# A change to a kernel

A Trainium2 kernel in raw Bass. Each change is traced through the code before it is run; then its result is given, and at the end why.

## The inputs

From the reference program:

~~~python
kernel_name = 'mk_perceiver_d2_seqx_r2_bd2e25'
~~~

The reference program's inputs, by name, type and shape:

~~~text
x: float32 [8, 64, 512]
ctx_768: float32 [8, 1601, 384]
mask_BxS_bf1: bool [8, 64]
mask_BxS2_bf1: bool [8, 1601]
L0_xattn_Wq: float32 [512, 512]
L0_xattn_Wk: float32 [384, 512]
L0_xattn_Wv: float32 [384, 512]
L0_xattn_Wout: float32 [512, 512]
L0_xattn_bout: float32 [512]
L0_attn_Wq: float32 [512, 512]
L0_attn_Wk: float32 [512, 512]
L0_attn_Wv: float32 [512, 512]
L0_ffn_router_weight: float32 [8, 512]
L0_ffn_router_bias: float32 [8]
L0_ffn_gate_up_proj: float32 [8, 512, 1024]
L0_ffn_gate_up_bias: float32 [8, 1024]
L0_ffn_down_proj: float32 [8, 512, 512]
L0_ffn_down_bias: float32 [8, 512]
L1_xattn_Wq: float32 [512, 128]
L1_xattn_Wk: float32 [384, 128]
L1_xattn_Wv: float32 [384, 512]
L1_xattn_W_film_in: float32 [512, 1024]
L1_xattn_b_film_in: float32 [1024]
L1_xattn_W_film_out: float32 [512, 1024]
L1_xattn_b_film_out: float32 [1024]
L1_xattn_g_norm_in: float32 [512]
L1_xattn_b_norm_in: float32 [512]
L1_xattn_g_norm_out: float32 [512]
L1_xattn_b_norm_out: float32 [512]
L1_xattn_g_ffn: float32 [512]
L1_xattn_b_ffn: float32 [512]
L1_xattn_W1: float32 [512, 2048]
L1_xattn_b1: float32 [2048]
L1_xattn_W2: float32 [2048, 512]
L1_xattn_b2: float32 [512]
L1_xattn_log_dt: float32 [512]
L1_xattn_A_re: float32 [512, 64]
L1_xattn_A_im: float32 [512, 64]
L1_xattn_C_re: float32 [512, 64]
L1_xattn_C_im: float32 [512, 64]
L1_xattn_D_skip: float32 [512]
L1_xattn_mod_gate: float32 []
L1_attn_Q: float32 [64, 512, 16]
L1_attn_K: float32 [64, 512, 16]
L1_attn_V: float32 [64, 512, 16]
L1_attn_W: float32 [512, 64, 16]
L1_ffn_W1: float32 [8, 512, 2048]
L1_ffn_b1: float32 [8, 2048]
L1_ffn_W2: float32 [8, 2048, 512]
L1_ffn_b2: float32 [8, 512]
L1_ffn_gate_W: float32 [512, 8]
L1_ffn_shared_W: float32 [512, 512]
L1_ffn_shared_b: float32 [512]
L1_ffn_gamma: float32 [512]
L1_ffn_beta: float32 [512]
~~~

## The kernel

This version passes the check below. Parts that the changes do not touch are left out, as marked.

~~~python
import math
from contextlib import ExitStack
import numpy as np
import concourse.bass as bass
from concourse import mybir
F32 = mybir.dt.float32
F32R = mybir.dt.float32r
U8 = mybir.dt.uint8
ALU = mybir.AluOpType
ACT = mybir.ActivationFunctionType
AXIS = mybir.AxisListType
P = 128
B, S, D = 8, 64, 512
# ... lines 14 to 16 left out
CTX, CD = 1601, 384
CC = CD // P
# ... lines 19 to 21 left out
PRIMED = 1
PAIR = 2
# ... lines 24 to 26 left out
class Core:
    def __init__(self, nc, ctx):
        self.nc, self.ctx = nc, ctx
    def sb(self, ctx, name, shape, dt=F32):
        return ctx.enter_context(self.nc.sbuf_tensor(name, list(shape), dt))
    def pb(self, ctx, name, shape, dt=F32):
# ... lines 33 to 41 left out
    def prime(engine, *semaphores):
        for semaphore in semaphores:
            engine.sem_inc(semaphore, PRIMED)
def bcast(v, parts=P):
    return v.partition_broadcast(parts)
def norm_stage(core, name, src, normed, normed_t, ident, gamma=None, beta=None, out=None):
    nc = core.nc
    with ExitStack() as ctx:
# ... lines 50 to 58 left out
        with nc.Block() as block:
            @block.vector
            def _(dve):
# ... lines 62 to 67 left out
                for t in range(TT):
                    nc.vector.tensor_scalar(normed[:, t, :], src[:, t, :], mv[:, t, 0:1], rstd[:, t:t + 1],
                                            ALU.subtract, ALU.mult).then_inc(normed_ready, 1)
# ... lines 71 to 74 left out
                if beta is not None:
                    for t in range(TT):
                        dve.wait_ge(normed_ready, TT + t + 1)
                        nc.vector.tensor_tensor(normed[:, t, :], normed[:, t, :], beta[:, :], ALU.add).then_inc(normed_ready, 1)
                if out is not None:
                    for t in range(TT):
                        dve.wait_ge(normed_ready, (steps - 1) * TT + t + 1)
                        nc.vector.tensor_tensor(out[:, t, :], out[:, t, :], normed[:, t, :], ALU.add)
# ... lines 83 to 89 left out
            if normed_t is not None:
# ... lines 91 to 98 left out
                def _(act):
                    for t in range(TT):
                        act.wait_ge(t_ready, t + 1)
                        nc.scalar.copy(normed_t[:, :, t * P:(t + 1) * P], tps[:, t, :, :])
def cross_attention_L0(core, normalise, x, xn, xt, k, ident, w):
    nc = core.nc
    H, DH = 8, 64
    PAIR = 2
    UNITS = PAIR * H // 2
    with ExitStack() as ctx:
        qp = core.sb(ctx, "x0_qp", [P, CC, H, TOK])
        with ExitStack() as c2:
# ... lines 111 to 121 left out
            with nc.Block() as block:
                @block.tensor
                def _(pe):
                    pe.wait_ge(wq_in, 32)
                    for m in range(KC):
                        for c in range(KC):
                            last = nc.tensor.matmul(ps[:, m, :], wq[:, c, m * P:(m + 1) * P], xt[:, c, :],
                                                    start=(c == 0), stop=(c == KC - 1))
                        last.then_inc(q_ready, 1)
                    for n in range(H * CC):
                        h, c = n // CC, n % CC
                        lo = (h % 2) * DH
                        pe.wait_ge(qt_ready, h // 2 + 1)
                        if n >= 4:
                            pe.wait_ge(qp_used, n - 3)
                        nc.tensor.matmul(ps[:, 4 + n % 4, :], wkt[lo:lo + DH, h // 2, c * P:(c + 1) * P],
                                         qt[lo:lo + DH, h // 2, :], start=True, stop=True).then_inc(qp_ready, 1)
                @block.scalar
                def _(act):
                    for m in range(KC):
                        act.wait_ge(q_ready, m + 1)
                        nc.scalar.mul(qt[:, m, :], ps[:, m, :], DH ** -0.5).then_inc(qt_ready, 1)
                    for n in range(H * CC):
                        act.wait_ge(qp_ready, n + 1)
                        nc.scalar.copy(qp[:, n % CC, n // CC, :], ps[:, 4 + n % 4, :]).then_inc(qp_used, 1)
        with ExitStack() as c2:
            EVEN = CTX + CTX % 2
            PIECE = CC * 512
            GR = -(-KT // 4)
            assert GR == -(-CTX // 512) == 4 and 4 * CD == PIECE
            groups = [(4 * g, min(KT, 4 * g + 4)) for g in range(GR)]
            columns = [(512 * n, min(512 * n + 512, CTX)) for n in range(GR)]
            PIECES = 2 * GR
            ROUNDS = B // PAIR
            PARTS = ((0, 0), (1, 0), (0, 1))
            cxt = core.sb(c2, "x0_cxt", [P, 2, CC, EVEN], F32R)
            cx = core.sb(c2, "x0_cx", [P, 2, KT, CD], F32R)
            stage = core.sb(c2, "x0_stage", [P, 2, PIECE])
            qs = core.sb(c2, "x0_qs", [P, 2, 2, CC, P], F32R)
            pr = core.sb(c2, "x0_pr", [P, CTX])
# ... lines 162 to 168 stand in the diff
            s_ps = core.pb(c2, "x0_s_ps", [P, 4 * 512])
            t_ps = core.pb(c2, "x0_t_ps", [P, 2, 512])
            o_ps = core.pb(c2, "x0_o_ps", [P, 512])
            ot_ps = core.pb(c2, "x0_ot_ps", [P, 512])
            in0, in1, in2, in3, pad_ready, high_ready, low_ready, qh_ready, qs_ready, s_ready, max_ready, exp_ready, inv_ready, \
                t_ready, pth_ready, pt_ready, o_ready, o_scaled, ot_ready, ot_stored = core.sems(
                    c2, "x0", "in0 in1 in2 in3 pad_ready high_ready low_ready qh_ready qs_ready s_ready max_ready exp_ready "
                    "inv_ready t_ready pth_ready pt_ready o_ready o_scaled ot_ready ot_stored")
            piece_in = (in0, in1, in2, in3)
            lent = x[:, :, :].rearrange("p t n -> p (t n)")
            slots = (lent[:, 0:PIECE], stage[:, 0, :], stage[:, 1, :], lent[:, PIECE:TT * D])
            def piece(n):
                if n < GR:
                    a, b = columns[n]
                    return (slots[n][:, 0:CC * (b - a)].rearrange("p (c n) -> p c n", c=CC), cxt[:, 0, :, a:b], cxt[:, 1, :, a:b])
                a, b = groups[n - GR]
                rows = P if b < KT else LAST
                return (slots[n - GR][0:rows, 0:(b - a) * CD].rearrange("p (t n) -> p t n", n=CD),
                        cx[0:rows, 0, a:b, :], cx[0:rows, 1, a:b, :])
            with nc.Block() as block:
                @block.sync
                def _(sp):
                    def load(b, n):
                        slot = piece(n)[0]
                        if n < GR:
                            lo, hi = columns[n]
                            sp.dma_start(slot, w["ctxT"][bass.ds(b, 1), :, lo:hi].rearrange("b (c p) n -> p (b c) n", p=P)
                                         ).then_inc(piece_in[n], 16)
                        else:
                            lo, hi = groups[n - GR]
                            source = w["ctx"][bass.ds(b, 1), lo * P:min(hi * P, CTX), :]
                            if hi < KT:
                                source = source.rearrange("b (t p) n -> p (b t) n", p=P)
                            else:
                                source = source.rearrange("b p n -> p b n")
                            sp.dma_start(slot, source).then_inc(piece_in[n - GR], 16)
                    for n in range(PIECES):
                        if n >= GR:
                            sp.wait_ge(low_ready, n - GR + 1)
                        load(0, n)
                        if n == GR - 1:
                            filters.load(sp)
                    with sp.Fori(0, B - 1) as b:
                        for n in range(PIECES):
                            sp.wait_ge(low_ready, b * PIECES + (PIECES + n - GR + 1))
                            load(b + 1, n)
                @block.gpsimd
                def _(pool):
                    nc.gpsimd.tensor_scalar(cxt[:, :, :, CTX:EVEN], ident[:, 0:2 * CC].rearrange("p (a c n) -> p a c n", a=2, n=1), 0.0, None,
                                            ALU.mult).then_inc(pad_ready, 1)
                    def low_parts(i, j, first):
                        for n in range(first, first + GR):
                            slot, high, low = piece(n)
                            pool.wait_ge(high_ready, (i * PAIR + j) * PIECES + n + 1)
                            nc.gpsimd.tensor_tensor(low, slot, high.bitcast(F32), ALU.subtract).then_inc(low_ready, 1)
                    low_parts(0, 0, 0)
                    with pool.Fori(0, ROUNDS) as i:
                        def queries(u):
                            j, r = u // 4, u % 4
# ... lines 228 to 237 stand in the diff
                        queries(2)
                        queries(3)
                        low_parts(i, 1, 0)
                        queries(4)
                        queries(5)
                        low_parts(i, 1, GR)
                        queries(6)
                        queries(7)
                        with pool.If(i < ROUNDS - 1):
                            low_parts(i, 2, 0)
                @block.tensor
                def _(pe):
                    core.prime(pe, s_ready, t_ready, o_ready)
                    pe.wait_ge(pad_ready, 1)
                    with pe.Fori(0, ROUNDS) as i:
                        def scores_and_turn(u):
                            if u == UNITS:
                                for g in range(GR):
                                    turn(u - 1, g)
                                return
                            j = u // 4
                            pe.wait_ge(qs_ready, i * UNITS + u + 1)
                            pe.wait_ge(exp_ready, i * UNITS + u + PRIMED)
                            for n, (a, b) in enumerate(columns):
                                if u % 4 == 0:
                                    pe.wait_ge(low_ready, (i * PAIR + j) * PIECES + n + 1)
                                b += b % 2
                                for m, (p, q) in enumerate(PARTS):
                                    for c in range(CC):
                                        last = nc.tensor.matmul(s_ps[:, a:b], qs[:, u % 2, p, c, :], cxt[:, q, c, a:b],
                                                                start=(m + c == 0), stop=(m + c == len(PARTS) + CC - 2))
                                if n == GR - 1:
                                    last.then_inc(s_ready, 1)
                                if u >= 1:
                                    turn(u - 1, n)
                        def turn(u, g):
                            a, b = groups[g]
                            if g == 0:
                                pe.wait_ge(exp_ready, i * UNITS + u + 1 + PRIMED)
                            pe.wait_ge(pt_ready, i * (UNITS * GR) + max(u * GR + g - 1, 0) + PRIMED)
                            for t in range(a, b):
                                rows = P if t < KT - 1 else LAST
                                last = nc.tensor.transpose(t_ps[0:rows, g % 2, (t - a) * P:(t - a + 1) * P],
                                                           pr[:, t * P:t * P + rows], ident[:, :])
                            last.then_inc(t_ready, 1)
                        def weigh(u):
                            j = u // 4
                            pe.wait_ge(o_scaled, i * UNITS + u + PRIMED)
                            for t in range(KT):
                                if t % 4 == 0:
                                    if u % 4 == 0:
                                        pe.wait_ge(low_ready, (i * PAIR + j) * PIECES + GR + t // 4 + 1)
                                    pe.wait_ge(pt_ready, i * (UNITS * GR) + u * GR + t // 4 + 1 + PRIMED)
                                rows = P if t < KT - 1 else LAST
                                for m, (p, q) in enumerate(PARTS):
                                    last = nc.tensor.matmul(o_ps[:, 0:CD], pt[0:rows, p, t, :], cx[0:rows, q, t, :],
                                                            start=(t + m == 0), stop=(t + m == KT - 1 + len(PARTS) - 1))
                            last.then_inc(o_ready, 1)
                        def turn_out(u):
                            pe.wait_ge(o_scaled, i * UNITS + u + 1 + PRIMED)
                            pe.wait_ge(ot_stored, i * UNITS + u + PRIMED)
                            for c in range(CC):
# ... lines 300 to 303 left out
                        for u in range(UNITS):
# ... lines 305 to 308 left out
                        turn_out(UNITS - 1)
                @block.vector
                def _(dve):
                    core.prime(dve, pt_ready, o_scaled, inv_ready)
                    dve.wait_ge(filters.dt_ready, 1)
                    with dve.Fori(0, ROUNDS) as i:
                        def row_max(u):
                            dve.wait_ge(s_ready, i * UNITS + u + 1 + PRIMED)
                            dve.wait_ge(exp_ready, i * UNITS + max(u - 1, 0) + PRIMED)
                            nc.vector.reduce_max(nmax[:, u % 2:u % 2 + 1], s_ps[:, 0:CTX], AXIS.X, negate=True).then_inc(max_ready, 1)
                        row_max(0)
                        for u in range(UNITS):
                            dve.wait_ge(exp_ready, i * UNITS + u + 1 + PRIMED)
                            nc.vector.reciprocal(inv[:, u % 2:u % 2 + 1], total[:, u % 2:u % 2 + 1]).then_inc(inv_ready, 1)
                            for g, (a, b) in enumerate(groups):
                                rows = P if b < KT else LAST
                                dve.wait_ge(pth_ready, i * (UNITS * GR) + u * GR + g + 1)
                                nc.vector.tensor_tensor(pt[0:rows, 1, a:b, :],
                                                        t_ps[0:rows, g % 2, 0:(b - a) * P].rearrange("p (t n) -> p t n", n=P),
                                                        pt[0:rows, 0, a:b, :].bitcast(F32), ALU.subtract).then_inc(pt_ready, 1)
                            if u + 1 < UNITS:
                                row_max(u + 1)
                            filters.vector_part(dve, i, u)
                            dve.wait_ge(o_ready, i * UNITS + u + 1 + PRIMED)
                            dve.wait_ge(inv_ready, i * UNITS + u + 1 + PRIMED)
                            if u >= 2:
                                dve.wait_ge(ot_ready, i * UNITS + u - 1)
# ... lines 336 to 338 left out
                def _(act):
                    core.prime(act, exp_ready, ot_stored)
                    filters.step_sizes(act)
                    def high_parts(i, j, first, last):
                        for n in range(first, last):
                            slot, high, _ = piece(n)
                            act.wait_ge(piece_in[n % GR], (i * PAIR + j) * 32 + (16 if n < GR else 32))
                            act.wait_ge(s_ready if n < GR else o_ready, i * UNITS + 4 * j + PRIMED)
                            nc.scalar.copy(high, slot).then_inc(high_ready, 1)
                    high_parts(0, 0, 0, GR)
                    with act.Fori(0, ROUNDS) as i:
                        def store_out(u):
                            j, r = u // 4, u % 4
                            act.wait_ge(ot_ready, i * UNITS + u + 1)
                            nc.scalar.copy(qp[:, :, 2 * r:2 * r + 2, bass.ds((i * PAIR + j) * S, S)],
                                           ot_ps[:, 0:CC * P].rearrange("p (c h s) -> p c h s", c=CC, h=2)).then_inc(ot_stored, 1)
                        def exponent(u):
                            act.wait_ge(max_ready, i * UNITS + u + 1)
                            act.wait_ge(inv_ready, i * UNITS + max(u - 1, 0) + PRIMED)
                            act.wait_ge(t_ready, (i * UNITS + u) * GR + PRIMED)
# ... lines 359 to 362 left out
                        for u in range(UNITS):
                            for g, (a, b) in enumerate(groups):
                                rows = P if b < KT else LAST
                                act.wait_ge(t_ready, i * (UNITS * GR) + u * GR + g + 1 + PRIMED)
                                act.wait_ge(o_ready, i * UNITS + u + PRIMED)
                                nc.scalar.copy(pt[0:rows, 0, a:b, :],
# ... lines 369 to 372 left out
                            if u + 1 < UNITS:
# ... lines 374 to 376 left out
                            if u == UNITS - 2:
# ... lines 378 to 384 left out
                        store_out(UNITS - 1)
        with ExitStack() as c2:
            wv = core.sb(c2, "x0_wv", [P, CC, D])
# ... lines 388 to 393 left out
            with nc.Block() as block:
# ... lines 395 to 401 left out
                def _(pe):
                    pe.wait_ge(wv_in, 16)
                    for m in range(KC):
                        for h in (2 * m, 2 * m + 1):
                            lo = (h % 2) * DH
                            for c in range(CC):
                                last = nc.tensor.matmul(a_ps[lo:lo + DH, m, :], wv[:, c, h * DH:(h + 1) * DH], qp[:, c, h, :],
                                                        start=(c == 0), stop=(c == CC - 1))
# ... lines 410 to 419 left out
                def _(act):
                    for m in range(KC):
                        act.wait_ge(a_ready, m + 1)
                        nc.scalar.copy(at[:, m, :], a_ps[:, m, :]).then_inc(at_ready, 1)
                @block.vector
                def _(dve):
                    dve.wait_ge(x_in, 32)
                    for t in range(TT):
                        nc.vector.tensor_tensor(x[:, t, :], x[:, t, :], bout[:, :], ALU.add).then_inc(xb_ready, 1)
                    for t in range(TT):
                        dve.wait_ge(y_ready, t + 1)
                        dve.wait_ge(xb_ready, t + 1)
                        nc.vector.tensor_tensor(x[:, t, :], x[:, t, :], y_ps[:, t, :], ALU.add)
def self_attention_L0(core, normalise, x, xt, ident, w):
    nc = core.nc
    HALF = KC // 2
    with ExitStack() as ctx:
# ... lines 437 to 463 left out
        with nc.Block() as block:
# ... lines 465 to 495 left out
            def _(dve):
                dve.wait_ge(in_tab, 48)
                for a in range(2):
# ... lines 499 to 504 left out
                    nc.vector.tensor_tensor(rot[:, a, 0:HALF, :], tmp[:, 0, :, :], tmp[:, 1, :, :], ALU.subtract).then_inc(rot_ready, 1)
                    nc.vector.tensor_tensor(rot[:, a, HALF:KC, :], tmp[:, 2, :, :], tmp[:, 3, :, :], ALU.add).then_inc(rot_ready, 1)
                for t in range(TT):
                    dve.wait_ge(s_ready, t + 1)
                    nc.vector.scalar_tensor_tensor(pr[:, t, :], r_ps[:, t, 0:P], D ** -0.5, mask[:, :],
                                                   ALU.mult, ALU.add).then_inc(sm_ready, 1)
# ... lines 511 to 519 left out
                for t in range(TT):
                    dve.wait_ge(y_ready, t + 1)
                    nc.vector.tensor_tensor(x[:, t, :], x[:, t, :], r_ps[:, t, :], ALU.add)
            @block.scalar
            def _(act):
                for t in range(TT):
                    act.wait_ge(v_ready, t + 1)
                    nc.scalar.copy(v[:, t, :], r_ps[:, t, :]).then_inc(vs_ready, 1)
# ... lines 528 to 531 left out
                for t in range(TT):
                    act.wait_ge(t_ready, t + 1)
                    nc.scalar.copy(pt[:, t, :], qk_ps[:, t, 0:P]).then_inc(pt_ready, 1)
# ... lines 535 to 539 left out
        self.before = core.sb(ctx, f"{name}_before", [P, P])
# ... lines 541 to 546 left out
def route(core, name, normed_t, weights, normalise, chosen, ident):
# ... lines 548 to 551 left out
    wr, br, before, bias, w_in, before_in = weights.wr, weights.br, weights.before, weights.bias, weights.w_in, weights.before_in
    KEPT, FILL, TAKEN = 2, -1.0, -2.0
    with ExitStack() as ctx:
# ... lines 555 to 567 left out
        with nc.Block() as block:
# ... lines 569 to 594 left out
            def _(act):
# ... lines 596 to 600 left out
                nc.scalar.copy(gate_t[:, :], g_ps[0:E, :])
            @block.vector
            def _(dve):
                done = [0]
                def step(instruction):
                    done[0] += 1
                    instruction.then_inc(steps, 1)
                def sync():
                    dve.wait_ge(steps, done[0])
# ... lines 610 to 613 left out
                if bias is not None:
                    step(nc.vector.tensor_tensor(sc[:, :, 0:E], logits, br[:, :].unsqueeze(1).broadcast_to([P, TT, E]), ALU.add))
# ... lines 616 to 630 left out
                step(nc.vector.tensor_tensor(red[:, 3, :], rep[:, :, 0], rep[:, :, 1], ALU.add))
# ... lines 632 to 638 left out
                nc.vector.tensor_scalar(away[:, :, :], picked[:, :, :], -NOWHERE, NOWHERE, ALU.mult, ALU.add).then_inc(away_ready, 1)
                dve.wait_ge(away_ready, 1)
                dve.wait_ge(n_ready, 1)
                nc.vector.tensor_tensor(slot[:, :, :], n_ps[:, 0:TT * E].rearrange("p (t e) -> p t e", e=E), away[:, :, :], ALU.add)
# ... lines 643 to 678 left out
def experts(core, name, normed, free, acc, chosen, weights, hidden, gated):
# ... lines 680 to 692 left out
    with ExitStack() as ctx:
# ... lines 694 to 728 left out
        with nc.Block() as block:
# ... lines 730 to 740 left out
            def _(pe):
# ... lines 742 to 747 left out
                core.prime(pe, t_ready, hot_ready, back_ready)
# ... lines 749 to 758 left out
                def each_turn(i, j, k, t):
                    pe.wait_ge(hot_ready, t + 1 + PRIMED)
                    pe.wait_ge(back_ready, t + PRIMED)
# ... lines 762 to 805 left out
            def _(dve):
                V = nc.vector
                def each_round(i, t):
                    dve.wait_ge(hot_ready, t + PRIMED)
                    for n, source in enumerate((slot, gate)):
                        V.tensor_copy(g2[:, n, :, :], source[:, :, bass.ds(i * PAIR, PAIR)].rearrange("p t e -> p e t")).then_inc(g2_ready, 1)
# ... lines 812 to 814 left out
                def take(t):
# ... lines 816 to 818 left out
                    V.scalar_tensor_tensor(y[:, 1, :], y_ps[:, :], gs[:, 0:1], y[:, 0, :].bitcast(F32), ALU.mult,
                                           ALU.subtract).then_inc(y_ready, 1)
# ... lines 821 to 823 left out
                def each_turn(i, j, k, t):
                    dve.wait_ge(t_ready, t + PRIMED)
# ... lines 826 to 834 left out
                    if gated:
                        for g in range(NG):
                            done = (t * NG + g) * STEPS
                            dve.wait_ge(up_ready, t * NG + g + 1)
                            for n in range(PER):
                                c = g * PER + n
                                V.tensor_scalar(tmp[:, 0, n, :], u_ps[:, g % 2, n, :], b1[:, j, c:c + 1], LIMIT,
                                                ALU.add, ALU.min).then_inc(parts, 1)
                            for n in range(PER):
                                c = g * PER + n
                                V.tensor_scalar(tmp[:, 1, n, :], u_ps[:, g % 2, PER + n, :], b1[:, j, HC + c:HC + c + 1], LIMIT,
                                                ALU.add, ALU.min).then_inc(parts, 1)
                            dve.wait_ge(parts, done + 2 * PER)
                            V.tensor_scalar(tmp[:, 2, :, :], tmp[:, 1, :, :], -LIMIT, 1.0, ALU.max, ALU.add).then_inc(parts, 1)
# ... lines 849 to 856 left out
                    dve.wait_ge(t_ready, t + 1 + PRIMED)
# ... lines 858 to 860 left out
                V.tensor_tensor(rows[:, 1, :, :], normed[:, :, :], rows[:, 0, :, :].bitcast(F32), ALU.subtract).then_inc(rows_ready, 1)
# ... lines 862 to 866 left out
                for r in range(TT):
                    V.tensor_tensor(acc[:, r, :], acc[:, r, :], a_ps[:, r, :], ALU.add)
# ... lines 869 to 896 left out
def moe_L1(core, normalise, x, xn, xt, ident, w):
    nc = core.nc
    with ExitStack() as ctx:
# ... lines 900 to 912 left out
        with ExitStack() as c2:
            s_ps = core.pb(c2, "m1_s_ps", [P, TT, 512])
            s_ready, b_ready, g_ready = core.sems(c2, "m1", "s_ready b_ready g_ready")
            with nc.Block() as block:
# ... lines 917 to 925 left out
                def _(dve):
                    dve.wait_ge(w_in, 64)
                    for t in range(TT):
                        dve.wait_ge(s_ready, t + 1)
                        nc.vector.tensor_tensor(acc[:, t, :], s_ps[:, t, :], rows[:, 0, :], ALU.add).then_inc(b_ready, 1)
# ... lines 931 to 941 left out
def self_attention_L1(core, normalise, x, xt, ident, w):
    nc = core.nc
    H, DH = 16, 64
# ... lines 945 to 950 left out
    with ExitStack() as ctx:
# ... lines 952 to 964 left out
        with nc.Block() as block:
            @block.sync
            def _(sp):
# ... lines 968 to 972 left out
                sp.dma_start(mask[:, :, :], w["mask_L1"].unsqueeze(1).broadcast_to([P, G, P])).then_inc(in_m, 16)
# ... lines 974 to 976 left out
        with nc.Block() as block:
# ... lines 978 to 1048 left out
            def _(act):
                for n in range(0, 2 * HC + 2 * TT):
                    act.wait_ge(p_ready, n + 1)
                    if n < 2 * HC:
                        nc.scalar.copy(qk[:, n // HC, n % HC, :], ps[:, n % 8, :]).then_inc(p_used, 1)
                    else:
                        m = n - 2 * HC
                        nc.scalar.copy(v[:, m // 2, (m % 2) * 512:(m % 2 + 1) * 512], ps[:, n % 8, :]).then_inc(p_used, 1)
                for u in range(U + 2):
# ... lines 1058 to 1060 left out
                    if 1 <= u <= U:
# ... lines 1062 to 1064 left out
                        nc.scalar.copy(pt[:, (u - 1) % 2, :, :], ps[:, t_bank[(u - 1) % 2], :].rearrange("p (g n) -> p g n", g=G)
                                       ).then_inc(pt_ready, 1)
                    if u >= 2:
# ... lines 1068 to 1072 left out
                        nc.scalar.copy(yt[lo:lo + DH, t % 2, (g // 2) * G:(g // 2 + 1) * G, :],
                                       ps[lo:lo + DH, y_bank[(u - 2) % 2], :].rearrange("p (c n) -> p c n", c=G)).then_inc(yt_ready, 1)
            @block.vector
            def _(dve):
                def add(dve, t):
                    dve.wait_ge(z_ready, t + 1)
                    nc.vector.scalar_tensor_tensor(x[:, t, :], ps[:, z_bank, :], z_scale, x[:, t, :],
                                                   ALU.mult, ALU.add).then_inc(z_used, 1)
                dve.wait_ge(in_m, 32)
                for u in range(U):
# ... lines 1083 to 1086 left out
                    nc.vector.scalar_tensor_tensor(pr[:, k, :, :], ps[:, s_bank[k], :].rearrange("p (g n) -> p g n", g=G), q_scale,
                                                   mask[:, :, :], ALU.mult, ALU.add).then_inc(steps, 1)
# ... lines 1089 to 1091 left out
                    nc.vector.tensor_tensor(pr[:, k, :, :], pr[:, k, :, :], red[:, k, 0, :].unsqueeze(2).broadcast_to([P, G, P]),
                                            ALU.subtract).then_inc(steps, 1)
# ... lines 1094 to 1098 left out
                    nc.vector.tensor_tensor(pr[:, k, :, :], pr[:, k, :, :], red[:, k, 2, :].unsqueeze(2).broadcast_to([P, G, P]),
                                            ALU.mult).then_inc(norm_ready, 1)
                    if u >= NG + 2 and (u - 2) % NG == 0:
                        add(dve, (u - 2) // NG - 1)
                add(dve, TT - 1)
FREQ = 2 * S
def transforms():
    l = np.arange(S)[:, None]
    re = np.arange(S + 1)
    im = np.arange(1, S)
    ang = lambda k: 2 * np.pi * ((l * k) % FREQ) / FREQ
    spec = np.concatenate([np.cos(ang(re)), -np.sin(ang(im))], 1)
    swapped = np.concatenate([-np.sin(ang(re)), np.cos(ang(im))], 1)
    k_re = np.concatenate([np.cos(ang(re)), np.cos(ang(im))], 1)
    k_im = np.concatenate([np.sin(ang(re)), -np.sin(ang(im))], 1)
    weight = np.where((re == 0) | (re == S), 1.0, 2.0) / FREQ
    inverse = np.concatenate([np.cos(ang(re)) * weight, -np.sin(ang(im)) * 2.0 / FREQ], 1).T
    return {"dft_x": np.stack([spec, swapped]).astype(np.float32),
            "dft_k": np.stack([k_re, k_im]).astype(np.float32),
            "dft_inverse": inverse.astype(np.float32)}
class FilterTiles:
    N = 64
    STEP = 8
    R = S // STEP
    PARTS = 8
    QUARTER = R // 4
    def __init__(self, core, ctx, k, scratch, w):
        self.core, self.k, self.w = core, k, w
        N, R, STEP = self.N, self.R, self.STEP
        self.par = core.sb(ctx, "k_par", [P, 4, KC, N])
        self.dts = core.sb(ctx, "k_dts", [P, KC])
        self.cur = core.sb(ctx, "k_cur", [P, 4, N])
        self.dt = core.sb(ctx, "k_dt", [P, 1])
        self.dta = core.sb(ctx, "k_dta", [P, 2, N])
# ... lines 1133 to 1139 stand in the diff
            ctx, "k", "k_in dt_ready steps mag_ready angles_ready powers_ready")
    def load(self, sp):
        sp.dma_start(self.dts[:, :], self.w["L1_xattn_log_dt"]).then_inc(self.k_in, 16)
        for n, name in enumerate(("A_re", "A_im", "C_re", "C_im")):
            sp.dma_start(self.par[:, n, :, :], self.w[f"L1_xattn_{name}"].rearrange("(c p) n -> p c n", p=P)).then_inc(self.k_in, 16)
    def step_sizes(self, act):
        act.wait_ge(self.k_in, 80)
        self.core.nc.scalar.activation(self.dts[:, :], self.dts[:, :], ACT.Exp).then_inc(self.dt_ready, 1)
    def scalar_part(self, act, i, part):
        A = self.core.nc.scalar
        if part == 1:
            act.wait_ge(self.mag_ready, i + 1)
            A.activation(self.mag[:, :, :], self.mag[:, :, :], ACT.Exp).then_inc(self.powers_ready, 1)
        elif part == 3:
            act.wait_ge(self.angles_ready, i + 1)
            for n in range(2):
                A.activation(self.pw[:, 1 - n, :, :], self.ang[:, n, :, :], ACT.Sin).then_inc(self.powers_ready, 1)
    def vector_part(self, dve, i, part):
        V = self.core.nc.vector
        N, R, STEP, QUARTER = self.N, self.R, self.STEP, self.QUARTER
        ang, turns = self.ang[:, 0, :, :], self.ang[:, 1, :, :]
        mag, pw, sm, u, dta, cur = self.mag, self.pw, self.sm, self.u, self.dta, self.cur
        mult = [b for b in range(STEP)] + [STEP * a for a in range(R)]
        PI2_HI = 6.28125
        PI2_LO = 2 * PI - PI2_HI
        ROUND = 1.5 * 2 ** 23
        TOP = float(np.nextafter(np.float32(PI), np.float32(0)))
        done = [0]
        def step(instruction):
            done[0] += 1
            instruction.then_inc(self.steps, 1)
        def sync():
            dve.wait_ge(self.steps, done[0])
        def quarter(n):
            for part in range(2):
                ua = u[:, part, n * QUARTER:(n + 1) * QUARTER, :].unsqueeze(2).broadcast_to([P, QUARTER, STEP, N])
                wb = pw[:, part, 0:STEP, :].unsqueeze(1).broadcast_to([P, QUARTER, STEP, N])
                step(V.tensor_tensor(self.ang[:, part, :, :].rearrange("p (a b) n -> p a b n", b=STEP), ua, wb, ALU.mult))
            sync()
            step(V.tensor_tensor(ang, ang, turns, ALU.add))
# ... lines 1180 to 1194 left out
                step(V.tensor_scalar(ang[:, m, :], dta[:, 1, :], float(f), None, ALU.mult))
        elif part == 1:
            step(V.tensor_scalar(turns, ang, 1 / (2 * PI), ROUND, ALU.mult, ALU.add))
            sync()
            step(V.tensor_scalar(turns, turns, ROUND, None, ALU.subtract))
            sync()
            step(V.scalar_tensor_tensor(ang, turns, -PI2_HI, ang, ALU.mult, ALU.add))
            sync()
            step(V.scalar_tensor_tensor(ang, turns, -PI2_LO, ang, ALU.mult, ALU.add))
        elif part == 2:
            step(V.tensor_scalar(turns, ang, PI / 2, -2 * PI, ALU.is_gt, ALU.mult))
            sync()
            step(V.scalar_tensor_tensor(turns, ang, PI / 2, turns, ALU.add, ALU.add))
            sync()
            step(V.tensor_scalar(ang, ang, TOP, -TOP, ALU.min, ALU.max))
            V.tensor_scalar(turns, turns, TOP, -TOP, ALU.min, ALU.max).then_inc(self.angles_ready, 1)
        elif part == 4:
            dve.wait_ge(self.powers_ready, i * 3 + 3)
            for a in range(2):
                step(V.tensor_tensor(pw[:, a, :, :], pw[:, a, :, :], mag[:, :, :], ALU.mult))
            sync()
            are, aim, cre, cim = (cur[:, n, :] for n in range(4))
            er, ei = sm[:, 0, :], pw[:, 1, 1, :]
            step(V.tensor_scalar(er, pw[:, 0, 1, :], -1.0, None, ALU.add))
            sync()
            step(V.tensor_tensor(sm[:, 1, :], cre, er, ALU.mult))
            step(V.tensor_tensor(sm[:, 2, :], cim, ei, ALU.mult))
            step(V.tensor_tensor(sm[:, 3, :], cre, ei, ALU.mult))
            step(V.tensor_tensor(sm[:, 4, :], cim, er, ALU.mult))
            step(V.tensor_tensor(sm[:, 5, :], are, are, ALU.mult))
            step(V.tensor_tensor(sm[:, 6, :], aim, aim, ALU.mult))
            sync()
            step(V.tensor_tensor(sm[:, 1, :], sm[:, 1, :], sm[:, 2, :], ALU.subtract))
            step(V.tensor_tensor(sm[:, 3, :], sm[:, 3, :], sm[:, 4, :], ALU.add))
            step(V.tensor_tensor(sm[:, 5, :], sm[:, 5, :], sm[:, 6, :], ALU.add))
# ... lines 1230 to 1246 stand in the diff
            step(V.tensor_tensor(t0, di, pi8, ALU.mult))
            step(V.tensor_tensor(u[:, 1, :, :], dr, pi8, ALU.mult))
            step(V.tensor_tensor(t1, di, pr8, ALU.mult))
            sync()
            step(V.tensor_tensor(u[:, 0, :, :], u[:, 0, :, :], t0, ALU.subtract))
            step(V.scalar_tensor_tensor(u[:, 1, :, :], u[:, 1, :, :], -1.0, t1, ALU.mult, ALU.subtract))
            sync()
            quarter(0)
        elif part == 6:
            quarter(1)
            sync()
            quarter(2)
        elif part == 7:
            quarter(3)
            sync()
            step(V.tensor_copy(self.k[:, bass.ds(i, 1), :].rearrange("p c l -> p (c l)"), self.kt[:, :]))
        if done[0]:
            sync()
            dve.sem_clear(self.steps)
def filter_spectrum(core, k, spec_k, ident, w):
    nc = core.nc
    with ExitStack() as ctx:
        kt = core.sb(ctx, "k_rows", [S, D])
        dft = core.sb(ctx, "k_dft", [S, 2, FREQ])
        t_ps = core.pb(ctx, "k_t_ps", [P, 512])
        f_ps = core.pb(ctx, "k_f_ps", [P, 2, 512])
        dft_in, t_ready, kt_ready, f_ready = core.sems(ctx, "s", "dft_in t_ready kt_ready f_ready")
        with nc.Block() as block:
            @block.sync
            def _(sp):
                sp.dma_start(dft[:, :, :], w["dft_k"].rearrange("a l f -> l a f")).then_inc(dft_in, 16)
            @block.tensor
            def _(pe):
                for c in range(KC):
# ... lines 1281 to 1292 left out
            def _(act):
                act.wait_ge(f_ready, 1)
                nc.scalar.copy(spec_k[:, :, :], f_ps[:, :, :])
def cross_attention_L1(core, normalise, x, xn, xt, k, ident, w):
    with ExitStack() as ctx:
        ct = core.sb(ctx, "x1_ct", [P, CC, TOK])
# ... lines 1299 to 1302 left out
def top_attention(core, normalise, xt, ct, ident, w):
    nc = core.nc
    H, DH, TOP = 4, 32, 32
# ... lines 1306 to 1308 left out
    with ExitStack() as ctx:
        qp = core.sb(ctx, "x1_qp", [P, CC, H, TOK])
        with ExitStack() as c2:
# ... lines 1312 to 1322 left out
            with nc.Block() as block:
                @block.tensor
                def _(pe):
# ... lines 1326 to 1330 left out
                    for n in range(H * CC):
                        h, c = n // CC, n % CC
# ... lines 1333 to 1337 left out
                def _(act):
                    act.wait_ge(q_ready, 1)
                    nc.scalar.mul(qt[:, :], ps[:, 0, :], DH ** -0.5).then_inc(qt_ready, 1)
                    for n in range(H * CC):
                        act.wait_ge(qp_ready, n + 1)
                        nc.scalar.copy(qp[:, n % CC, n // CC, :], ps[:, 4 + n % 4, :]).then_inc(qp_used, 1)
        cx = core.sb(ctx, "x1_cx", [P, PAIR, KT, CD])
        cxt = core.sb(ctx, "x1_cxt", [P, PAIR, CC, CTX])
        mask8 = core.sb(ctx, "x1_mask8", [P, CTX], U8)
        mask = core.sb(ctx, "x1_mask", [P, CTX])
        qs = core.sb(ctx, "x1_qs", [P, HALVES, CC, P])
# ... lines 1349 to 1359 left out
        cx_in0, cx_in1, cxt_in0, cxt_in1, m_in, two_in, mask_ready, qs_ready, s_ready, sc_copied, sc_ready, steps, \
            max_ready, chosen, sum_ready, left_ready, inv_ready, p_ready, mean_ready, a_ready, at_ready, c_ready, ct_ready = core.sems(
                ctx, "x1", "cx_in0 cx_in1 cxt_in0 cxt_in1 m_in two_in mask_ready qs_ready s_ready sc_copied sc_ready steps "
# ... lines 1363 to 1372 left out
        with nc.Block() as block:
            @block.sync
            def _(sp):
                sp.dma_start(two[:, :], w["two_eyes"]).then_inc(two_in, 16)
                def load(b, j, i):
                    if i is not None or j:
                        sp.wait_ge(mask_ready, i * PAIR + (PAIR + j) if i is not None else j)
                    sp.dma_start(mask8[:, :], w["mask_ctx"][bass.ds(b, 1), :].broadcast_to([P, CTX])).then_inc(m_in, 16)
# ... lines 1381 to 1384 left out
                    if i is not None:
                        sp.wait_ge(c_ready, i * PAIR + (j + 1 + PRIMED))
# ... lines 1387 to 1398 left out
            def _(pe):
                core.prime(pe, c_ready, a_ready)
                def scores(i, j, r, very_first=False):
                    unit = (i * PAIR + j) * HALVES + r
                    pe.wait_ge(qs_ready, unit + 1)
# ... lines 1404 to 1407 left out
                    for n in range(4):
                        a, b = 512 * n, min(512 * n + 512, CTX)
                        for c in range(CC):
                            last = nc.tensor.matmul(s_ps[:, a:b], qs[:, r, c, :], cxt[:, j, c, a:b],
                                                    start=(c == 0), stop=(c == CC - 1))
                    last.then_inc(s_ready, 1)
                def mean_attention(i, j):
                    b = i * PAIR + j
                    pe.wait_ge(p_ready, (b + 1) * HALVES + PRIMED)
                    pe.wait_ge(mean_ready, (b + 1) * HALVES)
                    pe.wait_ge(at_ready, b * 3 + PRIMED)
# ... lines 1419 to 1424 left out
                def weigh(i, j):
                    b = i * PAIR + j
                    pe.wait_ge(at_ready, (b + 1) * 3 + PRIMED)
                    pe.wait_ge(cx_in[j], (i + 1) * 32)
                    pe.wait_ge(ct_ready, b + PRIMED)
                    for c in range(CC):
# ... lines 1431 to 1448 left out
            def _(act):
                core.prime(act, at_ready, ct_ready)
# ... lines 1451 to 1456 left out
                def copy_scores(i, j, r, reused=True):
                    b = i * PAIR + j
                    act.wait_ge(s_ready, b * HALVES + r + 1)
                    if reused:
                        act.wait_ge(a_ready, b - 1 + PRIMED)
                    nc.scalar.copy(sc[:, j, r, :], s_ps[:, 0:CTX]).then_inc(sc_copied, 1)
# ... lines 1463 to 1470 left out
                def copy_attention(i, j):
                    b = i * PAIR + j
                    act.wait_ge(a_ready, b + 1 + PRIMED)
                    act.wait_ge(c_ready, b + PRIMED)
                    for lo, hi, rows in ((0, 8, P), (8, KT - 1, P), (KT - 1, KT, LAST)):
                        nc.scalar.copy(at[0:rows, lo:hi, :], a_ps[0:rows, lo * S:hi * S].rearrange("p (t n) -> p t n", n=S)).then_inc(at_ready, 1)
                def copy_out(i, j):
                    b = i * PAIR + j
                    act.wait_ge(c_ready, b + 1 + PRIMED)
                    nc.scalar.copy(ct[:, :, bass.ds(b * S, S)],
                                   c_ps[:, 0:CC * S].rearrange("p (c n) -> p c n", n=S)).then_inc(ct_ready, 1)
# ... lines 1482 to 1511 left out
            def _(pool):
                core.prime(pool, p_ready)
                def queries(i, j, r, very_first=False):
# ... lines 1515 to 1517 left out
                    nc.gpsimd.tensor_copy(qs[:, r, :, :].rearrange("p c (h s) -> p c h s", h=2),
                                          qp[:, :, 2 * r:2 * r + 2, bass.ds(b * S, S)]).then_inc(qs_ready, 1)
                def mask_scores(i, j, r):
# ... lines 1521 to 1523 left out
                    nc.gpsimd.tensor_tensor(sc[:, j, r, :], sc[:, j, r, :], mask[:, :], ALU.add).then_inc(sc_ready, 1)
                def keep_chosen(i, j, r):
                    pool.wait_ge(left_ready, (i * PAIR + j) * HALVES + r + 1)
                    nc.gpsimd.tensor_tensor(sc[:, j, r, :], sc[:, j, r, :], left[:, r, :], ALU.subtract).then_inc(p_ready, 1)
# ... lines 1528 to 1546 left out
            def _(dve):
                V = nc.vector
                def finish(i, j, r):
# ... lines 1550 to 1552 left out
                    dve.wait_ge(a_ready, b + PRIMED)
                    dve.wait_ge(inv_ready, b * HALVES + r + 1)
                    V.tensor_scalar(mean[:, r, :], two[:, :], red[:, r, 2:3], 1.0 / H, ALU.mult, ALU.mult).then_inc(mean_ready, 1)
                def pick(i, j, r, before=None):
                    unit = (i * PAIR + j) * HALVES + r
                    done = [0]
                    def step(instruction):
                        done[0] += 1
                        instruction.then_inc(steps, 1)
                        dve.wait_ge(steps, done[0])
                    dve.wait_ge(sc_ready, unit + 1)
                    if before:
                        dve.wait_ge(p_ready, unit - 1 + PRIMED)
                    step(V.memset(best[:, r, :], NEG))
                    for n in range(PICKS):
                        source = sc[:, j, r, :] if n == 0 else left[:, r, :]
                        step(V.max(best[:, r, 8 * n:8 * n + 8], source))
                        step(V.match_replace(left[:, r, :], best[:, r, 8 * n:8 * n + 8], source, TAKEN))
# ... lines 1571 to 1584 left out
def mixing(core, x, xn, xt, ct, spec_k, ident, w):
    nc = core.nc
    FC = 2048 // P
    with ExitStack() as ctx:
        y = core.sb(ctx, "mx_y", [P, TT, D])
        film = core.sb(ctx, "mx_film", [P, TT, 2 * D])
        with ExitStack() as c2:
            wv = core.sb(c2, "mx_wv", [P, CC, D])
# ... lines 1593 to 1604 left out
            with ExitStack() as c3:
# ... lines 1606 to 1608 left out
                with nc.Block() as block:
                    @block.sync
                    def _(sp):
                        sp.dma_start(wv[:, :, :], w["L1_xattn_Wv"].rearrange("(c p) n -> p c n", p=P)).then_inc(c_in, 16)
                        sp.dma_start(tm8[:, :], w["mask_x"].broadcast_to([P, TOK])).then_inc(c_in, 16)
# ... lines 1614 to 1616 left out
                        sp.dma_start(mg[:, :], w["L1_xattn_mod_gate"].broadcast_to([P, 1])).then_inc(f_in, 16)
# ... lines 1618 to 1624 left out
                    def _(pe):
                        pe.wait_ge(c_in, 32)
                        for m in range(KC):
                            for c in range(CC):
                                last = nc.tensor.matmul(ps[:, m, :], wv[:, c, m * P:(m + 1) * P], ct[:, c, :],
                                                        start=(c == 0), stop=(c == CC - 1))
# ... lines 1631 to 1646 left out
                    def _(dve):
# ... lines 1648 to 1653 left out
                        for n in range(4 * TT):
                            t, a, half = n // 4, n // 2 % 2, n % 2
                            dve.wait_ge(f_ready, n + 1)
                            V.tensor_tensor(films[a][:, t, half * D:(half + 1) * D], ps[:, 4 + n % 4, :],
                                            bf[:, a, half * D:(half + 1) * D], ALU.add).then_inc(f_used, 1)
                        dve.wait_ge(f_used, 4 * TT)
                        for a in range(2):
                            V.tensor_scalar(films[a][:, :, 0:D], films[a][:, :, 0:D], mg[:, 0:1], 1.0, ALU.mult, ALU.add)
                            V.tensor_scalar(films[a][:, :, D:2 * D], films[a][:, :, D:2 * D], mg[:, 0:1], None, ALU.mult)
            norm_stage(core, "n4", xn, xs, None, ident, gamma=rows[:, 0, :], beta=rows[:, 1, :])
            with ExitStack() as c3:
# ... lines 1665 to 1669 left out
                with nc.Block() as block:
# ... lines 1671 to 1697 left out
                    def _(dve):
# ... lines 1699 to 1701 left out
                        for t in range(TT):
                            dve.wait_ge(s_first, t + 1)
                            V.tensor_tensor(xs[:, t, :], xs[:, t, :], film_in[:, t, D:2 * D], ALU.add).then_inc(xs_ready, 1)
# ... lines 1705 to 1712 left out
                        for t in range(TT):
                            dve.wait_ge(y_ready, 2 * t + 2)
                            V.tensor_tensor(y[:, t, :], ps[:, 4 + t, :], skip[:, t, :], ALU.add).then_inc(s_last, 1)
                        for n, (other, op) in enumerate(((film[:, :, 0:D], ALU.mult), (film[:, :, D:2 * D], ALU.add), (xn[:, :, :], ALU.add))):
# ... lines 1717 to 1719 left out
        with ExitStack() as c2:
# ... lines 1721 to 1737 left out
            with ExitStack() as c3:
                u_ps = core.pb(c3, "ff_u_ps", [P, 2, 512])
                a_ps = core.pb(c3, "ff_a_ps", [P, TT, 512])
                with nc.Block() as block:
# ... lines 1742 to 1770 left out
                    def _(dve):
                        for t in range(TT):
                            nc.vector.tensor_tensor(y[:, t, :], y[:, t, :], rows[:, 4, :], ALU.add).then_inc(b_ready, 1)
                        dve.wait_ge(down_ready, FC)
                        for t in range(TT):
                            dve.wait_ge(b_ready, t + 1)
                            nc.vector.tensor_tensor(y[:, t, :], y[:, t, :], a_ps[:, t, :], ALU.add)
# ... lines 1778 to 1780 left out
        core = Core(nc, ctx)
# ... lines 1782 to 1872 left out
~~~

## The check

Each version is built for the chip and then run in the instruction-level simulator with its race detector on. The run must end, and the outputs must be finite and agree with the reference within bounds. A version can fail by a data race, a semaphore race, a deadlock, NaN or inf, wrong values, a read of memory that it has not written, or a refusal by the build. The simulator fills memory that was never written with NaN and refuses most reads of bytes that still belong to an earlier tile.

## Change 1, to the kernel above

~~~diff
--- before.py
+++ after.py
@@ -162,7 +162,7 @@
             pt = core.sb(c2, "x0_pt", [P, 2, KT, P], F32R)
             o = core.sb(c2, "x0_o", [P, 2, CD])
             filters = FilterTiles(core, c2, k, (xn, xt), w)
-            held = core.sb(c2, "x0_held", [P, 1])
+            qf = core.sb(c2, "x0_qf", [P, CC, P])
             nmax = core.sb(c2, "x0_nmax", [P, 2])
             total = core.sb(c2, "x0_total", [P, 2])
             inv = core.sb(c2, "x0_inv", [P, 2])
@@ -228,10 +228,11 @@
                             pool.wait_ge(s_ready, i * UNITS + max(u - 1, 0) + PRIMED)
                             source = qp[:, :, 2 * r:2 * r + 2, bass.ds((i * PAIR + j) * S, S)]
                             high, low = (qs[:, u % 2, part, :, :].rearrange("p c (h s) -> p c h s", h=2) for part in range(2))
-                            nc.gpsimd.tensor_copy(high, source).then_inc(qh_ready, 1)
-                            pool.wait_ge(qh_ready, i * UNITS + u + 1)
-                            nc.gpsimd.memset(held[:, :], 0.0)
-                            nc.gpsimd.tensor_tensor(low, source, high.bitcast(F32), ALU.subtract).then_inc(qs_ready, 1)
+                            full = qf[:, :, :].rearrange("p c (h s) -> p c h s", h=2)
+                            for copy in (high, full):
+                                nc.gpsimd.tensor_copy(copy, source).then_inc(qh_ready, 1)
+                            pool.wait_ge(qh_ready, i * (2 * UNITS) + 2 * u + 2)
+                            nc.gpsimd.tensor_tensor(low, full, high.bitcast(F32), ALU.subtract).then_inc(qs_ready, 1)
                         queries(0)
                         queries(1)
                         low_parts(i, 0, GR)
@@ -1133,7 +1134,7 @@
         self.mag = core.sb(ctx, "k_mag", [P, 2 * R, N])
         self.pw, self.ang = (s[:, :, :].rearrange("p t n -> p (t n)").rearrange("p (a m n) -> p a m n", a=2, n=N)
                              for s in scratch)
-        self.sm = core.sb(ctx, "k_sm", [P, 10, N])
+        self.sm = core.sb(ctx, "k_sm", [P, 8, N])
         self.u = core.sb(ctx, "k_u", [P, 2, R, N])
         self.kt = core.sb(ctx, "k_kt", [P, S])
         self.k_in, self.dt_ready, self.steps, self.mag_ready, self.angles_ready, self.powers_ready = core.sems(
@@ -1230,17 +1231,17 @@
             sync()
             step(V.reciprocal(sm[:, 5, :], sm[:, 5, :]))
             step(V.tensor_tensor(sm[:, 6, :], sm[:, 1, :], are, ALU.mult))
-            step(V.tensor_tensor(sm[:, 7, :], sm[:, 3, :], aim, ALU.mult))
-            step(V.tensor_tensor(sm[:, 8, :], sm[:, 3, :], are, ALU.mult))
-            step(V.tensor_tensor(sm[:, 9, :], sm[:, 1, :], aim, ALU.mult))
-            sync()
-            step(V.tensor_tensor(sm[:, 6, :], sm[:, 6, :], sm[:, 7, :], ALU.add))
-            step(V.tensor_tensor(sm[:, 8, :], sm[:, 8, :], sm[:, 9, :], ALU.subtract))
-            sync()
-            for n in (6, 8):
+            step(V.tensor_tensor(sm[:, 4, :], sm[:, 3, :], aim, ALU.mult))
+            step(V.tensor_tensor(sm[:, 7, :], sm[:, 3, :], are, ALU.mult))
+            step(V.tensor_tensor(sm[:, 2, :], sm[:, 1, :], aim, ALU.mult))
+            sync()
+            step(V.tensor_tensor(sm[:, 6, :], sm[:, 6, :], sm[:, 4, :], ALU.add))
+            step(V.tensor_tensor(sm[:, 7, :], sm[:, 7, :], sm[:, 2, :], ALU.subtract))
+            sync()
+            for n in (6, 7):
                 step(V.scalar_tensor_tensor(sm[:, n, :], sm[:, n, :], 2.0, sm[:, 5, :], ALU.mult, ALU.mult))
         elif part == 5:
-            dr, di = (sm[:, n, :].unsqueeze(1).broadcast_to([P, R, N]) for n in (6, 8))
+            dr, di = (sm[:, n, :].unsqueeze(1).broadcast_to([P, R, N]) for n in (6, 7))
             pr8, pi8 = pw[:, 0, STEP:STEP + R, :], pw[:, 1, STEP:STEP + R, :]
             t0, t1 = mag[:, 0:R, :], mag[:, R:2 * R, :]
             step(V.tensor_tensor(u[:, 0, :, :], dr, pr8, ALU.mult))
~~~

### Trace

1. The diff, hunk by hunk.
- Allocation: `held` [P,1] goes and `qf` [P,CC,P] F32 arrives in SBUF.
- `queries(u)`: the copy of `qp` into `high` becomes two copies, into `high` and `full` (a view of `qf`), each incrementing `qh_ready`. The wait becomes `i * (2 * UNITS) + 2 * u + 2`, the memset of `held` goes, and the subtraction reads `full` instead of `source`.
- `FilterTiles.__init__`: `sm` shrinks from 10 to 8 rows.
- Part 4: products move from rows 7, 8, 9 to rows 4, 7, 2; the result of row 8 moves to row 7.
- Part 5: `di` reads row 7.

2. Space, in bytes per partition, taking TOK=512, TT=KC=4 and KT=13 from B*S, D/P and 1601 rows. `qp` is 3·8·512·4 = 49152. `cxt` is 2·3·1602·4 = 38448. `cx` is 2·13·384·4 = 39936. `stage` is 12288, `qs` 2·2·3·128·4 = 6144, `pr` 6404, `pt` 13312, `o` 3072. These sum to 168756.

3. The filter tiles after the change: par 4096, dts 16, cur 1024, dt 4, dta 512, mag 4096, sm 2048, u 4096, kt 256, together 16148. With nmax, total and inv (24) and `qf` (3·128·4 = 1536) the sum is 186464. Adding x, xn and xt at 8192 each gives 211040, `k` at 1024 gives 212064, and an [P,P] `ident` of 512 gives 212576. The Trainium skill's SBUF page leaves about 208 KiB, so about 250 bytes remain.

4. Padding to 32 bytes would add 16 (cxt), 28 (pr), 16 (dts), 28 (dt) and 72 (the three pairs), in all 160, leaving about 100. On the same rule the old version held 212736 − 1536 + 512 + 32 = 211744. The growth is 992. It fits unless outer allocations in left-out lines exceed about 100 bytes; the printed lines name none. The margin is thin, and the 512 bytes cut from `sm` are what bring this sum under the limit.

5. Does any row of `sm` get overwritten early? Before the new products, the code runs `sm1 = sm1 - sm2`, `sm3 = sm3 + sm4`, `sm5 = sm5 + sm6`, then `sync()`. After that wait rows 2, 4 and 6 have no pending reader. The new writes are 5 (reciprocal), 6 = sm1·are, 4 = sm3·aim, 7 = sm3·are, 2 = sm1·aim. Their sources are rows 1, 3 and 5 and `cur`, and only row 5 is both read and written, in place by one instruction. No two writes share a row.

6. After the next `sync()`: row 6 = sm1·are + sm3·aim, and row 7 = sm3·are − sm1·aim. The old rows 6 and 8 held exactly these values. A further `sync()` precedes the scaling by 2·sm5 over rows (6, 7). Part 4 ends in `sync()` and `sem_clear`, and part 5 reads rows 6 and 7. Highest index is 7 in a tile of 8. The `steps` count is unchanged, because each replaced instruction stays one instruction. The printed uses of `sm` contain no other row 8 or 9; lines 1180 to 1194 are left out.

7. Does the `qh_ready` threshold match? Each round calls queries(0) to queries(7) once, two increments each, 16 = 2·UNITS per round. Round 0: u=0 waits 2, u=1 waits 4, u=7 waits 16. Round 1, u=3: 16 + 6 + 2 = 24, the copies issued so far being 16 + 8 = 24. Last, i=3, u=7: 48 + 16 = 64, issued 64. Each wait asks for every copy issued so far, so neither a missing increment nor an early pass arises. The printed code has no other waiter on `qh_ready`.

8. Who writes `qf` before its first read? The second loop trip copies `source` into `full` over all 3·2·64 = 384 elements, and the threshold covers that trip, so `low` reads written bytes. The copy is F32 to F32 and leaves the value intact; `high` remains the F32R copy, read through `bitcast(F32)`. The subtraction therefore gives the same residual. Every operand is in SBUF, legal for GpSimd, with the same p, c, h, s shape.

9. Can the copy into `full` for u+1 overwrite `qf` while the subtraction for u is reading? At u=0 and u=1 the pool waits `s_ready` ≥ 1, the primed value. At u=2 it waits 2, which shows that unit 0 has been scored, not unit 1. No semaphore therefore orders this write after that read directly. The pair is on one queue, with the `high` copy between them. The Trainium skill calls GPSIMD strict FIFO per Q7 core, and says core k serves partitions 16k to 16k+15 and starts N+1 only after its share of N. Reader and writer of a `qf` partition are the same core, so the old read precedes the new write. The skill's stale-byte warning concerns a core reading another core's partitions, which does not occur here.

10. What did the memset protect? `held` had no reader in the printed code, and its instruction carried no increment. The read after write on `high` is covered by the semaphore wait, not by spacing, so removing the memset takes away no edge.

11. Reuse of `qs` and `qp`: the wait `i * UNITS + max(u - 1, 0) + PRIMED` still shows unit u−2 scored before `qs[:, u % 2]` is refilled. For round 1, u=0 it is 9, all of round 0. `store_out` overwrites `qp` columns only after `ot_ready`, which depends on the scores and so on `qs_ready`. Both copies of `source` complete before the subtraction that raises `qs_ready`, so the added read is covered.

12. Weighing. The arithmetic in `sm` and the counts agree. The remaining doubts are the few spare bytes of SBUF and a detector that might demand a semaphore for the `qf` reuse on one engine. The riskiest access is the write of `full` for u+1 over the earlier read, closed by per-core FIFO order on the same partitions. The forecast is a pass.

Verdict before the run: it passes the check (chance of passing: 80 in 100).

### Result

The version failed with a data race.

~~~text
RaceCondition: Single-core race (core 0)
WRITE(x0_qf) without proper synchronization with prior op READ(x0_qf) which is Pool instruction #16, but this WRITE is only synchronized with Pool instructions through #15.
Prior Instruction I-470 :  PL TensorTensor wait:S[x0_qh_ready]>=R[Pool_tmp_467] out=[dt.float32r@x0_qs_set+384:[[1536, 128], [1, 384]]] in=[dt.float32@x0_qf_set:[[384, 128], [1, 384]], dt.float32@x0_qs_set:[[1536, 128], [1, 384]]] op=AluOpType.subtract  update:S[x0_qs_ready]++1
Current Instruction I-479 :  PL TensorCopy out=[dt.float32@x0_qf_set:[[384, 128], [1, 384]]] in=[dt.float32@x0_qp_set:R[Pool_tmp_477][[12288, 128], [4096, 3], [512, 2], [1, 64]]]  update:S[x0_qh_ready]++1
~~~

## Trying a fix

The prior operation is the subtraction, which reads `x0_qf` and writes the `low` half at `x0_qs_set+384`, slot 0; the current one is a copy into `full`. This fits units 0 and 1. The subtraction is Pool instruction #16, while the copy is ordered only through #15. In `queries(1)` the pool waits `s_ready` for 1, the primed value, and no wait asks for unit 0's `qs_ready`. The earlier `qh_ready` wait covers only copies. Step 9 traced this gap but closed it with queue order, which the check does not accept. The single `qf`, reused by every unit, set it off. A repair must order each refill after the previous subtraction completes. Waiting on `qs_ready` does that; a second `qf` would need 1536 more bytes.

~~~diff
--- before.py
+++ after.py
@@ -230,4 +230,5 @@
                             high, low = (qs[:, u % 2, part, :, :].rearrange("p c (h s) -> p c h s", h=2) for part in range(2))
                             full = qf[:, :, :].rearrange("p c (h s) -> p c h s", h=2)
+                            pool.wait_ge(qs_ready, i * UNITS + u)
                             for copy in (high, full):
                                 nc.gpsimd.tensor_copy(copy, source).then_inc(qh_ready, 1)
~~~

Each earlier unit adds one to `qs_ready`, so `i * UNITS + u` counts every subtraction before unit `u`, round ends included: 0 at the start, 8 at round 1. All of those stand earlier on the same queue, so no deadlock arises, and the unit's own increment comes after the wait. Memory is unchanged, and the failing version had already got past allocation. The remaining risk is a fault elsewhere, such as a left-out use of the moved `sm` rows. Chance of passing: 93 in 100.

The patched version passed the check.

The pass confirms that the wait gives the refill of `qf` the order the check asked for, and the check reported no second fault (not run on a chip). It cures the reported race. Placed before the loop, the wait also holds the copy into `high`, which does not need it; just before the copy into `full` would do. "covers only copies" is too narrow: "through #15" takes in every Pool instruction up to that one.

## Why change 1 failed

The deciding rule comes from the message: issue order on the Pool queue does not count as synchronization. Before the change there was no `qf`; the subtraction read `source` directly. By the GPSIMD page of the Trainium skill each core begins an instruction only after finishing its own share of the one before. Both accesses cover all 128 partitions from the same start, so the page gives no harm on a chip. The wait therefore supplies an order that the check requires; no fault on a chip has been shown for it to mend.

The trace in hindsight. Step 9 reached the exact pair and wrote "No semaphore therefore orders this write after that read directly". It then closed the question with "strict FIFO per Q7 core". The quoted sentence holds for the reported pair. It does not hold for unit 0 of a later round, where the `s_ready` wait for `i * UNITS + 1` already covers unit 7 and so its subtraction. The queue order answers for the chip, and the step assumed without checking that the race detector accepts it too. Step 12 named the doubt about the detector and still forecast a pass.

The printed code showed the difference. The version before the change also rewrote a single buffer, `held`, in every unit. That memset stood after `pool.wait_ge(qh_ready, i * UNITS + u + 1)`, a wait for a Pool copy issued after the previous unit's memset. By the message's "synchronized with Pool instructions through" count, such a wait covers the earlier instructions as well. The new copy into `full` stood before its own `qh_ready` wait and had no such cover until the patched version put a `qs_ready` wait in front of it.

Step 10 is right that no edge went with the memset, but it did not look at why that memset had been safe. The row tracing and the `qh_ready` counts hold on recount.

To carry over. When a change adds a single buffer that one Pool queue refills in each unit, find a wait or an explicit drain before the refill that covers the last read. Per-core order on the GPSIMD queue may keep the chip safe, but this check reports the race.
